# Expert phase: TensorE weight addressing from a precomputed per-slot start table, with loads hoisted and shared between the up and down projections

A Trainium2 kernel in raw Bass, reviewed for correctness before it was run.

## The reference

~~~python
import numpy as np
import jax
import jax.numpy as jnp
def _softmax(x, axis=-1):
    return jax.nn.softmax(x, axis=axis)
def _gelu(x):
    return jax.nn.gelu(x, approximate=True)
def _silu(x):
    return jax.nn.silu(x)
def _sigmoid(x):
    return jax.nn.sigmoid(x)
def _layernorm(x, axis=-1, eps=1e-05):
    m = jnp.mean(x, axis=axis, keepdims=True)
    v = jnp.var(x, axis=axis, keepdims=True)
    return (x - m) / jnp.sqrt(v + eps)
def _scatter_add(tgt, idx, src, axis=0):
    return tgt.at[idx].add(src)
def _segment_sum(src, seg, n):
    return jax.ops.segment_sum(src, seg, n)
kernel_name = 'mk_conv_attn_hybrid_d2_conv_nchw512_r4_80571e'
def setup_inputs(seed: int=0):
    np.random.seed(seed)
    _w = jnp.asarray
    def _rec_inputs():
        import jax
        import jax.numpy as jnp
        _gk = jax.random.key(seed)
        x = -0.0002928 + 1 * jax.random.normal(jax.random.fold_in(_gk, 1), (8, 128, 32, 32), jnp.float32)
        return x
    x = _rec_inputs()
    def _L0_conv_setup():
        import jax, jax.numpy as jnp
        import numpy as np
        NUM_HEADS = 8
        HEAD_DIM = 16
        SCALE = HEAD_DIM ** (-0.5)
        key = jax.random.key(seed)
        k_x, k_wp, k_bp, k_wo, k_bo = jax.random.split(key, 5)
        C = 128
        inner = NUM_HEADS * HEAD_DIM
        return {'x': jax.random.normal(k_x, (8, C, 32, 32), dtype=jnp.float32), 'w_proj': jax.random.normal(k_wp, (C, 3 * inner), dtype=jnp.float32) * C ** (-0.5), 'b_proj': jax.random.normal(k_bp, (3 * inner,), dtype=jnp.float32) * 0.02, 'w_out': jax.random.normal(k_wo, (inner, C), dtype=jnp.float32) * inner ** (-0.5), 'b_out': jax.random.normal(k_bo, (C,), dtype=jnp.float32) * 0.02}
    _L0_conv_all = _L0_conv_setup()
    _L0_conv_in = {k: v for k, v in _L0_conv_all.items() if k in ('w_proj', 'b_proj', 'w_out', 'b_out')}
    del _L0_conv_all
    def _L1_attn_setup():
        import jax, jax.numpy as jnp
        import numpy as np
        Q_THRESH = 0.25
        K_THRESH = 0.25
        V_THRESH = 0.3
        MASK_THRESH = 0.1
        NEG_INF = -1000000000.0
        def _spike(u, threshold):
            return (u >= threshold).astype(u.dtype)
        key = jax.random.key(seed)
        k1, k2, k3, k4 = jax.random.split(key, 4)
        B, L, D = (4, 1024, 128)
        x_seq = jax.random.normal(k1, (B, L, D), dtype=jnp.float32)
        Wq = jax.random.normal(k2, (D, D), dtype=jnp.float32) / np.sqrt(D)
        Wk = jax.random.normal(k3, (D, D), dtype=jnp.float32) / np.sqrt(D)
        Wv = jax.random.normal(k4, (D, D), dtype=jnp.float32) / np.sqrt(D)
        return {'x_seq': x_seq, 'Wq': Wq, 'Wk': Wk, 'Wv': Wv}
    _L1_attn_all = _L1_attn_setup()
    _L1_attn_in = {k: v for k, v in _L1_attn_all.items() if k in ('Wq', 'Wk', 'Wv')}
    del _L1_attn_all
    def _L1_ffn_setup():
        import jax, jax.numpy as jnp
        import numpy as np
        E, D, H = (8, 128, 512)
        B, N = (8, 128)
        key = jax.random.key(seed)
        ks = jax.random.split(key, 4)
        def init(k, shape, fan_in):
            return jax.random.normal(k, shape, jnp.float32) * (1.0 / np.sqrt(fan_in))
        return {'x': jax.random.normal(ks[0], (B, N, D), jnp.float32), 'Wr': init(ks[1], (D, E), D), 'br': jnp.zeros((E,), jnp.float32), 'W1': init(ks[2], (E, D, H), D), 'b1': jnp.zeros((E, H), jnp.float32), 'W2': init(ks[3], (E, H, D), H), 'b2': jnp.zeros((E, D), jnp.float32)}
    _L1_ffn_all = _L1_ffn_setup()
    _L1_ffn_in = {k: v for k, v in _L1_ffn_all.items() if k in ('Wr', 'br', 'W1', 'b1', 'W2', 'b2')}
    del _L1_ffn_all
    return {'x': x, 'L0_conv_w_proj': _L0_conv_in['w_proj'], 'L0_conv_b_proj': _L0_conv_in['b_proj'], 'L0_conv_w_out': _L0_conv_in['w_out'], 'L0_conv_b_out': _L0_conv_in['b_out'], 'L1_attn_Wq': _L1_attn_in['Wq'], 'L1_attn_Wk': _L1_attn_in['Wk'], 'L1_attn_Wv': _L1_attn_in['Wv'], 'L1_ffn_Wr': _L1_ffn_in['Wr'], 'L1_ffn_br': _L1_ffn_in['br'], 'L1_ffn_W1': _L1_ffn_in['W1'], 'L1_ffn_b1': _L1_ffn_in['b1'], 'L1_ffn_W2': _L1_ffn_in['W2'], 'L1_ffn_b2': _L1_ffn_in['b2']}
def reference(x, L0_conv_w_proj, L0_conv_b_proj, L0_conv_w_out, L0_conv_b_out, L1_attn_Wq, L1_attn_Wk, L1_attn_Wv, L1_ffn_Wr, L1_ffn_br, L1_ffn_W1, L1_ffn_b1, L1_ffn_W2, L1_ffn_b2):
    import jax
    import jax.numpy as jnp
    def _L0_conv_ref(x, w_proj, b_proj, w_out, b_out):
        import jax, jax.numpy as jnp
        import numpy as np
        NUM_HEADS = 8
        HEAD_DIM = 16
        SCALE = HEAD_DIM ** (-0.5)
        B, C, H, W = x.shape
        N = H * W
        tokens = x.reshape(B, C, N).transpose(0, 2, 1)
        qkv = (tokens @ w_proj + b_proj).reshape(B, N, NUM_HEADS, 3 * HEAD_DIM)
        q, k, v = jnp.split(qkv, 3, axis=-1)
        attn = jnp.einsum('bihd,bjhd->bijh', q, k) * SCALE
        attn = jax.nn.softmax(attn, axis=2)
        res = jnp.einsum('bijh,bjhd->bihd', attn, v).reshape(B, N, NUM_HEADS * HEAD_DIM)
        out = res @ w_out + b_out + tokens
        return out.transpose(0, 2, 1).reshape(B, C, H, W)
    def _L1_attn_ref(x_seq, Wq, Wk, Wv):
        import jax, jax.numpy as jnp
        import numpy as np
        Q_THRESH = 0.25
        K_THRESH = 0.25
        V_THRESH = 0.3
        MASK_THRESH = 0.1
        NEG_INF = -1000000000.0
        def _spike(u, threshold):
            return (u >= threshold).astype(u.dtype)
        B, L, D = x_seq.shape
        u_q = jnp.einsum('bld,ed->ble', x_seq, Wq)
        u_k = jnp.einsum('bld,ed->ble', x_seq, Wk)
        u_v = jnp.einsum('bld,ed->ble', x_seq, Wv)
        s_q = _spike(u_q, Q_THRESH)
        s_k = _spike(u_k, K_THRESH)
        s_v = _spike(u_v, V_THRESH)
        score = jnp.einsum('bld,bmd->blm', s_q, s_k)
        causal = jnp.triu(jnp.ones((L, L), dtype=bool), k=1)
        score = jnp.where(causal, NEG_INF, score)
        router_mask = (score > MASK_THRESH).astype(x_seq.dtype)
        out_spike = jnp.einsum('blm,bmd->bld', router_mask, s_v)
        return out_spike
    def _L1_ffn_ref(x, Wr, br, W1, b1, W2, b2):
        import jax, jax.numpy as jnp
        import numpy as np
        E, D, H = (8, 128, 512)
        B, N = (8, 128)
        b, n, d = x.shape
        xt = x.reshape(-1, d)
        route_prob = jax.nn.softmax(xt.astype(jnp.float32) @ Wr + br, axis=-1)
        routes = jnp.argmax(route_prob, axis=-1)
        p_max = jnp.max(route_prob, axis=-1)
        def expert_step(acc, inp):
            w1, bb1, w2, bb2, e = inp
            h = jax.nn.gelu(xt @ w1 + bb1, approximate=False)
            y = h @ w2 + bb2
            return (acc + y * (routes == e)[:, None].astype(y.dtype), None)
        out, _ = jax.lax.scan(expert_step, jnp.zeros_like(xt), (W1, b1, W2, b2, jnp.arange(E)))
        out = out * (p_max / jax.lax.stop_gradient(p_max))[:, None]
        return out.reshape(b, n, d)
    def _gn(v, G=32, eps=1e-05):
        B_, C_, H_, W_ = v.shape
        g = v.reshape(B_, G, C_ // G, H_, W_)
        m = jnp.mean(g, axis=(2, 3, 4), keepdims=True)
        s = jnp.var(g, axis=(2, 3, 4), keepdims=True)
        return ((g - m) / jnp.sqrt(s + eps)).reshape(v.shape)
    def _ln_c(v, eps=1e-06):
        m = jnp.mean(v, axis=1, keepdims=True)
        s = jnp.var(v, axis=1, keepdims=True)
        return (v - m) / jnp.sqrt(s + eps)
    def _ln_t(v, eps=1e-05):
        m = jnp.mean(v, axis=-1, keepdims=True)
        s = jnp.var(v, axis=-1, keepdims=True)
        return (v - m) / jnp.sqrt(s + eps)
    def _to_tokens(v):
        B_, C_, H_, W_ = v.shape
        return v.reshape(B_, C_, H_ * W_).transpose(0, 2, 1)
    def _from_tokens(t, like):
        B_, C_, H_, W_ = like.shape
        return t.transpose(0, 2, 1).reshape(B_, C_, H_, W_)
    x = _L0_conv_ref(x, L0_conv_w_proj, L0_conv_b_proj, L0_conv_w_out, L0_conv_b_out)
    t = _to_tokens(x)
    t = t + _L1_attn_ref(_ln_t(t), L1_attn_Wq, L1_attn_Wk, L1_attn_Wv)
    t = t + _L1_ffn_ref(_ln_t(t), L1_ffn_Wr, L1_ffn_br, L1_ffn_W1, L1_ffn_b1, L1_ffn_W2, L1_ffn_b2)
    x = _from_tokens(t, x)
    return x
_drawn_inputs = setup_inputs
def setup_inputs(seed=0):
    import zlib
    import numpy as np
    out = dict(_drawn_inputs(seed))
    spreads = {'L1_ffn_br': (0.0, 0.8), 'L1_ffn_b1': (0.0, 2.0), 'L1_ffn_b2': (0.0, 2.0)}
    factors = {'L1_ffn_Wr': 8.0, 'L1_ffn_W1': 8.0, 'L1_ffn_W2': 8.0}
    for name, (base, spread) in spreads.items():
        noise = np.random.default_rng([zlib.crc32(name.encode()), seed]).standard_normal(out[name].shape)
        drawn = base * np.exp(spread * noise) if base else spread * noise
        out[name] = jnp.asarray(drawn.astype(out[name].dtype))
    for name, factor in factors.items():
        out[name] = (out[name] * factor).astype(out[name].dtype)
    return out
~~~

## The kernel before

This version passed the check below.

Parts that the change does not touch are left out, as marked.

~~~python
import concourse.bass as bass
from concourse import mybir
from contextlib import ExitStack
F32 = mybir.dt.float32
BF16 = mybir.dt.bfloat16
I32 = mybir.dt.int32
U32 = mybir.dt.uint32
ALU = mybir.AluOpType
ACT = mybir.ActivationFunctionType
AX = mybir.AxisListType
B, C, N = 8, 128, 1024
HEADS, DH = 8, 16
G = 2
HG = HEADS // G
GROWS = HG * DH
P = 128
KT = N // P
HALF = N // 2
TILES = B * KT
QK_SCALE = DH ** -0.5
Q_THRESH, K_THRESH, V_THRESH, MASK_THRESH = 0.25, 0.25, 0.3, 0.1
LN_EPS = 1e-5
E, HID = 8, 512
HC = HID // P
HB = B // 2
HT = HB * KT
SLOTS = HT + E - 1
TERMS = [(0, 0), (0, 1), (0, 2), (1, 0), (1, 1), (2, 0)]
KROWS = DH * len(TERMS)
MROWS = 2
RUNS = [(0, 3), (1, 2), (2, 1)]
STACK_DMAS = len(TERMS) + len(RUNS)
BANKS_A = 6
ITEMS = KT * 2 * HG
KEYS = 2 * G
RING_KINDS = ("score", "v", "proj", "max", "mrow", "sums", "spread", "out")
V_AT, PROJ_AT, SUMS_AT, SPREAD_AT, OUT_AT = 3, 4, 9, 14, 18
MAX_FROM, MAX_OVER, LAST_ROW_AT = 1, 57, 60
# ... lines 39 to 47 left out
LAST_ROW = [("mrow", (HG - 1, 0)), ("mrow", (HG - 1, 1))]
def finish_jobs(g):
# ... lines 50 to 52 left out
    return jobs
def step_list(key, first=False, project=True, ahead=True):
    g = key % G
    side = []
# ... lines 57 to 80 left out
START = first_list()
BODY = step_list(1) + step_list(2) + step_list(3) + step_list(0)
BEFORE_LAST = step_list(1) + step_list(2, project=False)
END = last_list()
# ... lines 85 to 88 left out
LOOPS = B // 2 - 1
R0, RB = ring_uses(START), ring_uses(BODY)
R_END = R0 + LOOPS * RB + ring_uses(BEFORE_LAST)
# ... lines 92 to 102 left out
def wait_emptied(eng, s_empty, b, uses):
# ... lines 104 to 107 left out
    for n in latest.values():
        bank, count = emptied(b, n)
        eng.wait_ge(s_empty[bank], count)
def attention_kernel(nc, sb, psum, sem, x, w_proj, b_proj, w_out, b_out, t_all, ident, identb, parts_dram):
    xp = [sb(f"xp{i}", [P, N], F32) for i in range(2)]
# ... lines 113 to 157 left out
    FIRST_NUMBERS = ({3: -1, 0: 0}, {3: -1, 0: 0}, {3: -1, 0: 0})
    W_DMAS = 2 * (1 + G) + 2 * G
    N_CONST = 1 + G + 3
    N_PERM = 3
    SUM_ROW = DH
    PARTS_DMAS = 2 * G
# ... lines 164 to 180 left out
    with nc.Block() as block:
        @block.sync
        def _(sp):
            sp.dma_start(xp[0][:, :], x[0]).then_inc(s_xp[0], 16)
            b_parts = b_proj.rearrange("(g h t d) -> t g d h", g=G, h=HG, t=3)
            for s in range(2):
                sp.dma_start(w_raw[s][:, :].rearrange("c (h d) -> c h d", d=DH), w_part(s)).then_inc(s_w, 16)
                for g in range(G):
                    sp.dma_start(b_qk[s][g * HG * DH:(g + 1) * HG * DH, :], b_parts[s, g].unsqueeze(2),
                                 allow_slow_non_contiguous=True).then_inc(s_w, 16)
            for g in range(G):
                heads = slice(g * HG, (g + 1) * HG)
# ... lines 193 to 254 left out
        def _(pool):
            pool.memset(ident[:, :], 0.0).then_inc(s_gp, 1)
            pool.memset(identb[:, :], 0.0).then_inc(s_gp, 1)
            pool.memset(pick[:, :], 0.0).then_inc(s_gp, 1)
# ... lines 259 to 280 left out
        def _(pe):
            def run(i, base, jobs, steps):
# ... lines 283 to 285 left out
                for key, kind, args in jobs:
                    g, nxt = key % G, (key + 1) % KEYS
                    if kind in ("pv", "last_pv"):
# ... lines 289 to 295 left out
                        for h in range(HG):
                            mm = pe.matmul(outT[half][32 * h:32 * h + 32, :], v_sb[gg][:, kt, h, :],
                                           probs[:, kt % 2, h, half * HALF:(half + 1) * HALF],
                                           start=(kt == 0), stop=(kt == KT - 1))
                        mm.then_inc(s_pv, 1)
                        continue
                    needs = [n - BANKS_A]
# ... lines 303 to 354 left out
                    elif kind == "out":
                        if args[0] == 0:
                            pe.wait_ge(s_xr, batch_of[key] * 16)
                        for q in range(2):
# ... lines 359 to 362 left out
                            mm = pe.matmul(dst, xr[:, tok], ident[:, :], start=False, stop=True)
                    mm.then_inc(s_fill, 1)
                    n += 1
            pe.sem_inc(s_pv, 4)
# ... lines 367 to 420 left out
        def _(dve):
            def run(i, base, jobs, steps):
                step_of, batch_of, _ = steps
                n, before = base - 1, None
                for key, kind, args in jobs:
# ... lines 426 to 441 left out
                    elif kind == "max":
# ... lines 443 to 445 left out
                        if qt == KT - 1 and half == 1:
# ... lines 447 to 450 left out
                            dve.tensor_scalar(m_parts[:, h, :, 0], m_all[:, :], -1.0, None,
                                              ALU.mult).then_inc(s_mcol, 1)
                            dve.wait_ge(s_mcol, done * 2 + 2)
                            dve.scalar_tensor_tensor(out=m_parts[:, h, :, 1], in0=m_all[:, :], scalar=-1.0,
# ... lines 455 to 461 left out
                    elif kind == "spread":
                        half = args[0]
                        dve.tensor_tensor(o_n[(key + 1) % G][:, half * HALF:(half + 1) * HALF], o_sb[:, half, :], ps[:, :],
                                          ALU.mult).then_inc(s_empty[bank], 1)
                    elif kind == "out":
                        first = batch_of[key] * KT + (args[0] * 2 - KT)
# ... lines 468 to 472 left out
            for s in range(2):
                dve.tensor_copy(w_qk[s][:, :].rearrange("c (g d h) -> c g h d", g=G, d=DH),
                                w_raw[s][:, :].rearrange("c (g h d) -> c g h d", g=G, d=DH)).then_inc(s_perm, 1)
            dve.tensor_scalar(b_q[:, :], b_qk[0][:, :], QK_SCALE, None, ALU.mult).then_inc(s_perm, 1)
            dve.wait_ge(s_const, N_CONST)
            run(0, 0, START, FIRST_NUMBERS)
# ... lines 479 to 482 left out
            run(0, R_END, END, numbers(LOOPS))
def tile_of(ap, n):
    return ap[:, bass.ds(n, 1), :].rearrange("p a s -> p (a s)")
def token_statistics(nc, sb, sem, t_all, h):
    stats = sb("stats", [P, HT, 6], F32)
    mv = sb("mv", [P, HT, 2], F32)
# ... lines 489 to 492 left out
    with nc.Block() as block:
        @block.vector
        def _(dve):
            with dve.Fori(0, HB) as b:
                for k in range(KT):
                    dve.bn_stats(tile_of(stats, b * KT + k), tile_of(t_all, b * KT + (h * HT + k))).then_inc(s_stat, 1)
            dve.wait_ge(s_stat, HT)
            for k in range(HT):
                last = dve.bn_aggr(mv[:, k, :], stats[:, k, :])
            last.then_inc(s_stat, 1)
            dve.wait_ge(s_stat, HT + 1)
            dve.tensor_scalar(std[:, :], mv[:, :, 1], LN_EPS, None, ALU.add).then_inc(s_stat, 1)
            dve.wait_ge(s_std, 1)
            dve.reciprocal(rstd[:, :], std[:, :])
# ... lines 507 to 510 left out
    return mv, rstd
def normalise(eng, out, t_all, mv, rstd, h, n):
    return eng.tensor_scalar(out, tile_of(t_all, n + h * HT), mv[:, bass.ds(n, 1), 0], rstd[:, bass.ds(n, 1)],
                             ALU.subtract, ALU.mult)
BANKS = 8
MASKS = [(m, lo, min(lo + HALF, N)) for m in range(KT) for lo in range(m * P, N, HALF)]
TURN_SPIKE = [("turn", (j,)) for j in range(2)] + [("spike", (s, half)) for s in range(2) for half in range(2)]
SPIKE_V = [("spike_v", (j,)) for j in range(2)]
COUNT = [("count", (j,)) for j in range(4)]
MASK = [("mask", m) for m in MASKS]
SPIKE_FIRST = TURN_SPIKE + SPIKE_V
SPIKE_BODY = MASK + TURN_SPIKE + COUNT + SPIKE_V
SPIKE_LAST = MASK + COUNT
assert len(SPIKE_FIRST) == BANKS and len(SPIKE_BODY) % BANKS == 0
def spike_use(b, n):
    return n % BANKS, b * (len(SPIKE_BODY) // BANKS) + (BANKS + n) // BANKS
def spike_kernel(nc, sb, psum, sem, h, w_t, wq, wk, wv, t_all, mv, rstd, ident, sync_too, gpsimd_too):
    w_raw = sb("w_raw", [P, 3, C], F32)
    z = sb("z", [P, KT, C], F32)
# ... lines 530 to 542 left out
    with nc.Block() as block:
# ... lines 544 to 557 left out
        def _(pe):
            if h == 0:
                pe.wait_ge(s_w, 48)
                for n in range(3):
                    mm = pe.transpose(bank[0][:, n * C:(n + 1) * C], w_raw[:, n, :], ident[:, :])
                mm.then_inc(s_wt, 1)
                pe.wait_ge(s_wc, 1)
            def use(b, n, kind, args, tiles):
# ... lines 566 to 596 left out
                elif kind == "count":
                    for q in range(2):
                        l = args[0] * 2 + q
                        for m in range(l + 1):
                            mm = pe.matmul(out[:, q * C:(q + 1) * C], mask[:, m, l * P:(l + 1) * P],
                                           spikes_v[:, m, :], start=(m == 0), stop=(m == l))
                mm.then_inc(s_fill, 1)
            for n, (kind, args) in enumerate(SPIKE_FIRST):
                use(0, n - BANKS, kind, args, KT)
# ... lines 606 to 626 left out
        def _(dve):
            def normalise_batch(b):
                for k in range(KT):
                    normalise(dve, z[:, k, :], t_all, mv, rstd, h, b * KT + k).then_inc(s_z, 1)
            def use(b, n, kind, args):
                i, emptied = spike_use(b, n)
                if kind == "turn":
                    return
                dve.wait_ge(s_fill, b * len(SPIKE_BODY) + (BANKS + n + 1))
                ps = bank[i]
                if kind == "spike":
                    s, half = args
                    dve.tensor_scalar(spikes[s][:, half * HALF:(half + 1) * HALF], ps[:, :], (Q_THRESH, K_THRESH)[s],
                                      None, ALU.is_ge).then_inc(s_empty[i], 1)
                elif kind == "spike_v":
                    dve.tensor_scalar(spikes_v[:, args[0] * 4:args[0] * 4 + 4, :],
                                      ps[:, :].rearrange("p (q c) -> p q c", c=C), V_THRESH, None,
                                      ALU.is_ge).then_inc(s_empty[i], 1)
                elif kind == "mask":
                    m, lo, hi = args
                    at = lo
                    if lo == m * P:
                        last = dve.scalar_tensor_tensor(out=mask[:, m, lo:lo + P], in0=ps[:, 0:P], scalar=MASK_THRESH,
                                                        in1=causal[:, :], op0=ALU.is_gt, op1=ALU.mult)
                        at = lo + P
                    if at < hi:
                        last = dve.tensor_scalar(mask[:, m, at:hi], ps[:, at - lo:hi - lo], MASK_THRESH, None, ALU.is_gt)
                    last.then_inc(s_empty[i], 1)
                elif kind == "count":
                    tiles = t_all[:, bass.ds(b * KT + (h * HT + args[0] * 2), 2), :]
                    dve.tensor_tensor(tiles, tiles, ps[:, 0:2 * C].rearrange("p (q c) -> p q c", c=C),
                                      ALU.add).then_inc(s_empty[i], 1)
            dve.wait_ge(s_c, 2)
            normalise_batch(0)
            for n, (kind, args) in enumerate(SPIKE_FIRST):
                use(0, n - BANKS, kind, args)
            with dve.Fori(0, HB - 1) as b:
                normalise_batch(b + 1)
                for n, (kind, args) in enumerate(SPIKE_BODY):
                    use(b, n, kind, args)
            for n, (kind, args) in enumerate(SPIKE_LAST):
                use(HB - 1, n, kind, args)
def routing_kernel(nc, sb, psum, sem, h, wr, br, t_all, z_all, mv, rstd, ident, pos, slot_expert, gain):
    w_r = sb("w_r", [P, E], F32)
    b_r = sb("b_r", [P, E], F32)
    zt = sb("r_zt", [P, 2, HALF], F32)
    before = sb("before", [P, P], BF16)
    ones = sb("ones", [P, P], BF16)
    rank = sb("rank", [P, E], F32)
    slot_no = sb("slot_no", [P, SLOTS], F32)
    logit = sb("logit", [P, HT, E], F32)
    prob = sb("prob", [P, HT, E], F32)
    work = sb("work", [P, HT, E], F32)
    chosen = sb("chosen", [P, HT, E], BF16)
    col = [sb(f"col{i}", [P, HT], F32) for i in range(6)]
    keep = sb("keep", [P, E, HT], F32)
    count = sb("count", [P, E, HT], F32)
    upto = sb("upto", [P, E, HT], F32)
    total = sb("total", [P, E], F32)
    total_i = sb("total_i", [P, E], I32)
    tiles_i = sb("tiles_i", [P, E], I32)
    tiles_e = sb("tiles_e", [P, E], F32)
    end_e = sb("end_e", [P, E], F32)
    base_e = sb("base_e", [P, E], F32)
    ones_e = sb("ones_e", [P, E], F32)
    past = sb("past", [P, SLOTS, E], F32)
    slot_f = sb("slot_f", [P, SLOTS], F32)
    ps_t = [psum(f"r_turn{i}", [P, HALF], F32) for i in range(2)]
    ps_logit = psum("ps_logit", [P, HT * E], F32)
    ps_before = psum("ps_before", [P, HT * E], F32)
    ps_count = psum("ps_count", [P, HT * E], F32)
    s_w = sem("r_w")
    s_c = sem("r_c")
# ... lines 700 to 708 left out
    DVE_CONST = 2
    with nc.Block() as block:
        @block.sync
        def _(sp):
            sp.dma_start(w_r[:, :], wr).then_inc(s_w, 16)
            sp.dma_start(b_r[:, :], br.partition_broadcast(P)).then_inc(s_w, 16)
        @block.gpsimd
        def _(pool):
# ... lines 717 to 721 left out
            pool.iota(rank[:, :], [[-1, E]], base=E, channel_multiplier=0,
                      allow_small_or_imprecise_dtypes=True).then_inc(s_c, 1)
            pool.iota(slot_no[:, :], [[1, SLOTS]], base=0, channel_multiplier=0,
                      allow_small_or_imprecise_dtypes=True).then_inc(s_c, 1)
            pool.wait_ge(s_c, 7)
            pool.affine_select(out=before[:, :], in_=before[:, :], compare_op=ALU.is_gt, fill=0.0, base=0,
                               pattern=[[1, P]], channel_multiplier=-1).then_inc(s_c, 1)
        @block.tensor
        def _(pe):
            pe.wait_ge(s_w, 32)
            for b in range(HB):
                pe.wait_ge(s_z, b * KT + KT)
                for j in range(2):
                    for q in range(4):
                        mm = pe.transpose(ps_t[j][:, q * P:(q + 1) * P], z_all[:, h * HT + b * KT + 4 * j + q, :], ident[:, :])
                    mm.then_inc(s_turn, 1)
                for j in range(2):
                    pe.wait_ge(s_zt, b * 2 + (j + 1))
                    for q in range(4):
                        t = b * KT + 4 * j + q
                        mm = pe.matmul(ps_logit[:, t * E:(t + 1) * E], zt[:, j, q * P:(q + 1) * P], w_r[:, :],
                                       start=True, stop=True)
                mm.then_inc(s_logit, 1)
            pe.wait_ge(s_chosen, 1)
            pe.wait_ge(s_c, 8)
            flat = chosen[:, :, :].rearrange("p t e -> p (t e)")
            pe.matmul(ps_before[:, :], before[:, :], flat, start=True, stop=True).then_inc(s_sum, 1)
            pe.matmul(ps_count[:, :], ones[:, :], flat, start=True, stop=True).then_inc(s_sum, 1)
        @block.scalar
        def _(act):
# ... lines 752 to 758 left out
        def _(dve):
# ... lines 760 to 764 left out
            def over_e(column):
                return column.unsqueeze(2).broadcast_to([P, HT, E])
            with dve.Fori(0, HB) as b:
                for k in range(KT):
                    normalise(dve, tile_of(z_all, b * KT + (h * HT + k)), t_all, mv, rstd, h, b * KT + k).then_inc(s_z, 1)
            dve.wait_ge(s_w, 32)
            dve.wait_ge(s_c, 8)
# ... lines 772 to 778 left out
            step(dve.reciprocal(col[2][:, :], col[1][:, :]))
            step(dve.tensor_tensor(work[:, :, :], prob[:, :, :], over_e(col[2][:, :]), ALU.mult))
            step(dve.tensor_reduce(col[3][:, :], work[:, :, :], AX.X, ALU.max))
            step(dve.reciprocal(col[4][:, :], col[3][:, :]))
            step(dve.tensor_tensor(gain[:, h * HT:(h + 1) * HT], col[3][:, :], col[4][:, :], ALU.mult))
            step(dve.tensor_tensor(prob[:, :, :], work[:, :, :], over_e(col[3][:, :]), ALU.is_ge))
            step(dve.tensor_tensor(work[:, :, :], prob[:, :, :], rank[:, :].unsqueeze(1).broadcast_to([P, HT, E]),
                                   ALU.mult))
            step(dve.tensor_reduce(col[5][:, :], work[:, :, :], AX.X, ALU.max))
            dve.tensor_tensor(chosen[:, :, :], work[:, :, :], over_e(col[5][:, :]), ALU.is_ge).then_inc(s_chosen, 1)
            dve.wait_ge(s_sum, 2)
            step(dve.tensor_copy(count[:, :, :], ps_count[:, :].rearrange("p (t e) -> p e t", e=E)))
            step(dve.tensor_tensor_scan(upto[:, :, :].rearrange("p e t -> p (e t)"),
                                        keep[:, :, :].rearrange("p e t -> p (e t)"),
                                        count[:, :, :].rearrange("p e t -> p (e t)"), 0.0, ALU.mult, ALU.add))
            step(dve.tensor_scalar(total_i[:, :], upto[:, :, HT - 1], float(P - 1), None, ALU.add))
            step(dve.tensor_scalar(tiles_i[:, :], total_i[:, :], 7, None, ALU.arith_shift_right))
            step(dve.tensor_copy(tiles_e[:, :], tiles_i[:, :]))
            step(dve.tensor_tensor_scan(end_e[:, :], ones_e[:, :], tiles_e[:, :], 0.0, ALU.mult, ALU.add))
            step(dve.tensor_tensor(total[:, :], end_e[:, :], tiles_e[:, :], ALU.subtract))
            step(dve.tensor_scalar(base_e[:, :], total[:, :], float(P), None, ALU.mult))
            step(dve.tensor_tensor(upto[:, :, :], upto[:, :, :], count[:, :, :], ALU.subtract))
            step(dve.tensor_tensor(count[:, :, :], upto[:, :, :], base_e[:, :].unsqueeze(2).broadcast_to([P, E, HT]),
                                   ALU.add))
            step(dve.tensor_tensor(upto[:, :, :], count[:, :, :], ps_before[:, :].rearrange("p (t e) -> p e t", e=E),
                                   ALU.add))
            step(dve.tensor_tensor(work[:, :, :], upto[:, :, :].rearrange("p e t -> p t e"), chosen[:, :, :], ALU.mult))
            step(dve.tensor_reduce(col[0][:, :], work[:, :, :], AX.X, ALU.add))
            step(dve.tensor_copy(pos[:, h * HT:(h + 1) * HT], col[0][:, :]))
            step(dve.tensor_tensor(past[:, :, :], slot_no[:, :].unsqueeze(2).broadcast_to([P, SLOTS, E]),
                                   end_e[:, :].unsqueeze(1).broadcast_to([P, SLOTS, E]), ALU.is_ge))
            step(dve.tensor_reduce(slot_f[:, :], past[:, :, :], AX.X, ALU.add))
            step(dve.tensor_scalar(slot_expert[:, h, :], slot_f[:, :], float(E - 1), None, ALU.min))
def expert_kernel(nc, sb, psum, sem, h, weights, s_ew, s_sent, ident, slot_expert, rows_in, rows_out, gpsimd_too):
    w1_sb, b1_sb, w2_sb, b2_sb = weights
    RING = 4
    x_in = sb("x_in", [P, RING, C], F32)
    xt = sb("xt", [P, 2, P], F32)
    hid_b = sb("hid_b", [P, 2, HID], F32)
    hid = sb("hid", [P, 2, HID], F32)
    hid_t = sb("hid_t", [P, 2, HID], F32)
    y = sb("y", [P, RING, C], F32)
    ps_x = [psum(f"ps_x{i}", [P, HALF], F32) for i in range(2)]
    ps_h = [psum(f"ps_h{i}", [P, HALF], F32) for i in range(2)]
    ps_t = [psum(f"ps_t{i}", [P, HALF], F32) for i in range(2)]
    ps_y = [psum(f"ps_y{i}", [P, HALF], F32) for i in range(2)]
    s_x = [sem(f"e_x{i}") for i in range(RING)]
    s_turn = sem("e_turn")
    s_xt = sem("e_xt")
    s_up = sem("e_up")
    s_bias = sem("e_bias")
    s_gelu = sem("e_gelu")
    s_ht = sem("e_ht")
    s_htc = sem("e_htc")
    s_down = sem("e_down")
    s_y = sem("e_y")
    s_st = [sem(f"e_st{i}") for i in range(RING)]
    AHEAD = 7
    assert (SLOTS - AHEAD) % RING == 0
    def rounds(i, n):
        return i + n // RING
    with nc.Block() as block:
        @block.sync
        def _(sp):
            def row(s):
                return s * P if isinstance(s, int) else sp.snap(s * P)
            def load(s, r, turned=None):
                first = row(s)
                if turned is not None:
                    sp.wait_ge(s_turn, turned)
                sp.dma_start(x_in[:, r, :], rows_in[bass.ds(first, P), :]).then_inc(s_x[r], 16)
            def store(s, r):
                first = row(s)
                sp.wait_ge(s_y, s + 1)
                sp.dma_start(rows_out[bass.ds(first, P), :], y[:, r, :]).then_inc(s_st[r], 16)
            sp.wait_ge(s_sent[h], 16 * HT)
            for s in range(RING):
                load(s, s)
            for s in range(1, AHEAD):
                load(s + 3, (s + 3) % RING, s)
                if s >= 3:
                    store(s - 3, (s - 3) % RING)
            with sp.Fori(0, (SLOTS - AHEAD) // RING - 1) as i:
                for j in range(RING):
                    n = AHEAD + j
                    load(i * RING + (n + 3), (n + 3) % RING, i * RING + n)
                    store(i * RING + (n - 3), (n - 3) % RING)
            for s in range(SLOTS - RING, SLOTS):
                if s + 3 <= SLOTS:
                    load(s + 3, (s + 3) % RING, s)
                store(s - 3, (s - 3) % RING)
            for s in range(SLOTS - 3, SLOTS):
                store(s, s % RING)
            for r in range(RING):
                sp.wait_ge(s_st[r], 16 * len(range(r, SLOTS, RING)))
        @block.gpsimd
        def _(pool):
            gpsimd_too(pool)
        @block.tensor
        def _(pe):
            def turn(s, n, i):
                pe.wait_ge(s_x[n % RING], rounds(i, n) * 16 + 16)
                if n >= 2:
                    pe.wait_ge(s_xt, s - 1)
                pe.transpose(ps_x[n % 2][:, 0:P], x_in[:, n % RING, :], ident[:, :]).then_inc(s_turn, 1)
            def up(s, n):
                e = pe.value_load(slot_expert[0:1, h, bass.ds(s, 1)], min_val=0, max_val=E - 1)
                pe.wait_ge(s_xt, s + 1)
                if n >= 2:
                    pe.wait_ge(s_bias, s - 1)
                pe.matmul(ps_h[n % 2][:, :], xt[:, n % 2, :], tile_of(w1_sb, e), start=True, stop=True).then_inc(s_up, 1)
            def hidden_turn(s, n):
                pe.wait_ge(s_gelu, s + 1)
                if n >= 2:
                    pe.wait_ge(s_htc, s - 1)
                for k in range(HC):
                    mm = pe.transpose(ps_t[n % 2][:, k * P:(k + 1) * P], hid[:, n % 2, k * P:(k + 1) * P], ident[:, :])
                mm.then_inc(s_ht, 1)
            def down(s, n):
                e = pe.value_load(slot_expert[0:1, h, bass.ds(s, 1)], min_val=0, max_val=E - 1)
                pe.wait_ge(s_htc, s + 1)
                if n >= 2:
                    pe.wait_ge(s_y, s - 1)
                w = w2_sb[:, bass.ds(e, 1), :, :].rearrange("p a k c -> p (a k) c")
                for k in range(HC):
                    mm = pe.matmul(ps_y[n % 2][:, 0:C], hid_t[:, n % 2, k * P:(k + 1) * P], w[:, k, :],
                                   start=(k == 0), stop=(k == HC - 1))
                mm.then_inc(s_down, 1)
            pe.wait_ge(s_ew, 64)
            turn(0, 0, 0)
            up(0, 0)
            turn(1, 1, 0)
            def body(s, n, i):
                up(s, n)
                turn(s + 1, n + 1, i)
                hidden_turn(s - 1, n - 1)
                if n >= 2:
                    down(s - 2, n - 2)
            for s in range(1, AHEAD):
                body(s, s, 0)
            with pe.Fori(0, (SLOTS - AHEAD) // RING) as i:
                for j in range(RING):
                    body(i * RING + (AHEAD + j), AHEAD + j, i)
            s = SLOTS - 1
            hidden_turn(s, s)
            down(s - 1, s - 1)
            down(s, s)
        @block.scalar
        def _(act):
            def copy_xt(s, n):
                act.wait_ge(s_turn, s + 1)
                if n >= 2:
                    act.wait_ge(s_up, s - 1)
                act.activation(xt[:, n % 2, :], ps_x[n % 2][:, 0:P], ACT.Copy).then_inc(s_xt, 1)
            def gelu(s, n):
                act.wait_ge(s_bias, s + 1)
                if n >= 2:
                    act.wait_ge(s_ht, s - 1)
                act.activation(hid[:, n % 2, :], hid_b[:, n % 2, :], ACT.Gelu).then_inc(s_gelu, 1)
            copy_xt(0, 0)
            copy_xt(1, 1)
            gelu(0, 0)
            def body(s, n):
                copy_xt(s + 1, n + 1)
                gelu(s, n)
            for s in range(1, AHEAD):
                body(s, s)
            with act.Fori(0, (SLOTS - AHEAD) // RING) as i:
                for j in range(RING):
                    body(i * RING + (AHEAD + j), AHEAD + j)
        @block.vector
        def _(dve):
            def bias(s, n):
                e = dve.value_load(slot_expert[0:1, h, bass.ds(s, 1)], min_val=0, max_val=E - 1)
                dve.wait_ge(s_up, s + 1)
                if n >= 2:
                    dve.wait_ge(s_gelu, s - 1)
                dve.tensor_tensor(hid_b[:, n % 2, :], ps_h[n % 2][:, :], tile_of(b1_sb, e), ALU.add).then_inc(s_bias, 1)
            def copy_ht(s, n):
                dve.wait_ge(s_ht, s + 1)
                if n >= 2:
                    dve.wait_ge(s_down, s - 1)
                dve.tensor_copy(hid_t[:, n % 2, :], ps_t[n % 2][:, :]).then_inc(s_htc, 1)
            def result(s, n, i):
                e = dve.value_load(slot_expert[0:1, h, bass.ds(s, 1)], min_val=0, max_val=E - 1)
                dve.wait_ge(s_down, s + 1)
                if n >= RING:
                    dve.wait_ge(s_st[n % RING], rounds(i, n) * 16)
                dve.tensor_tensor(y[:, n % RING, :], ps_y[n % 2][:, 0:C], tile_of(b2_sb, e), ALU.add).then_inc(s_y, 1)
            dve.wait_ge(s_ew, 64)
            bias(0, 0)
            def body(s, n, i):
                bias(s, n)
                copy_ht(s - 1, n - 1)
# ... lines 973 to 982 left out
            result(s, s, 0)
def scatter(pool, h, z_all, pos, rows_in, s_sent):
    for t in range(h * HT, (h + 1) * HT):
        pool.indirect_dma_start(rows_in[h], bass.IndirectOffsetOnAxis(ap=pos[:, t:t + 1], axis=0),
                                z_all[:, t, :], None).then_inc(s_sent[h], 16)
def gather(pool, h, z_all, pos, rows_out, s_sent, s_back):
    pool.wait_ge(s_sent[h], 16 * HT)
    for t in range(h * HT, (h + 1) * HT):
        pool.indirect_dma_start(z_all[:, t, :], None, rows_out[h],
                                bass.IndirectOffsetOnAxis(ap=pos[:, t:t + 1], axis=0)).then_inc(s_back[t // KT], 16)
def result_kernel(nc, sb, psum, sem, z_all, t_all, gain, ident, out, s_back, gpsimd_too):
    RING = 4
# ... lines 995 to 1000 left out
    with nc.Block() as block:
# ... lines 1002 to 1005 left out
        def _(dve):
            for t in range(TILES):
                dve.wait_ge(s_back[t // KT], 16 * KT)
                dve.scalar_tensor_tensor(out=t_all[:, t, :], in0=z_all[:, t, :], scalar=gain[:, t:t + 1],
                                         in1=t_all[:, t, :], op0=ALU.mult, op1=ALU.add).then_inc(s_add, 1)
        @block.tensor
        def _(pe):
            for n in range(2 * B):
# ... lines 1014 to 1016 left out
                for q in range(4):
                    mm = pe.transpose(ps[n % RING][:, q * P:(q + 1) * P], t_all[:, 4 * n + q, :], ident[:, :])
                mm.then_inc(s_ot, 1)
        @block.scalar
        def _(act):
# ... lines 1022 to 1031 left out
                             out_t[:, n % RING, :]).then_inc(s_out[n % RING], 16)
            for r in range(RING):
                sp.wait_ge(s_out[r], 16 * len(range(r, 2 * B, RING)))
def build(nc, x, w_proj, b_proj, w_out, b_out, wq, wk, wv, wr, br, w1, b1, w2, b2, out):
    rows_in = [nc.dram_tensor(f"rows_in{h}", [(SLOTS + 1) * P, C], F32).ap() for h in range(2)]
    rows_out = [nc.dram_tensor(f"rows_out{h}", [SLOTS * P, C], F32).ap() for h in range(2)]
    parts_dram = nc.dram_tensor("parts_dram", [2, G, 3, GROWS, N], BF16).ap()
    def allocators(ctx, tag=""):
        return (lambda n, s, d: ctx.enter_context(nc.sbuf_tensor(n + tag, s, d)),
                lambda n, s, d: ctx.enter_context(nc.psum_tensor(n + tag, s, d)),
                lambda n: ctx.enter_context(nc.semaphore(n + tag)))
    with ExitStack() as top:
        sb, _, sem = allocators(top)
        t_all = sb("t_all", [P, TILES, C], F32)
        ident = sb("ident", [P, P], F32)
        identb = sb("identb", [P, P], BF16)
        with ExitStack() as ctx:
            attention_kernel(nc, *allocators(ctx), x, w_proj, b_proj, w_out, b_out, t_all, ident, identb, parts_dram)
        zeros = sb("zeros", [P, C], F32)
        w_t = sb("w_t", [P, 3, C], F32)
        z_all = sb("z_all", [P, TILES, C], F32)
        pos = sb("pos", [P, TILES], U32)
        gain = sb("gain", [P, TILES], F32)
        slot_expert = sb("slot_expert", [P, 2, SLOTS], I32)
        w1_sb = sb("w1_sb", [P, E, HID], F32)
        w2_sb = sb("w2_sb", [P, E, HC, C], F32)
        b1_sb = sb("b1_sb", [P, E, HID], F32)
        b2_sb = sb("b2_sb", [P, E, C], F32)
        s_ew = sem("e_w")
        s_clear = sem("e_clear")
        s_zero = sem("e_zero")
        s_sent = [sem(f"e_sent{h}") for h in range(2)]
        s_back = [sem(f"e_back{b}") for b in range(B)]
        def clear_and_load(sp):
            sp.wait_ge(s_clear, 1)
            for h in range(2):
                sp.dma_start(rows_in[h].rearrange("(s p) c -> p s c", p=P),
                             zeros[:, :].unsqueeze(1).broadcast_to([P, SLOTS + 1, C])).then_inc(s_zero, 16)
            sp.dma_start(w1_sb[:, :, :], w1.rearrange("e c h -> c e h")).then_inc(s_ew, 16)
            sp.dma_start(w2_sb[:, :, :, :], w2.rearrange("e (k p) c -> p e k c", p=P)).then_inc(s_ew, 16)
            sp.dma_start(b1_sb[:, :, :], b1.partition_broadcast(P)).then_inc(s_ew, 16)
            sp.dma_start(b2_sb[:, :, :], b2.partition_broadcast(P)).then_inc(s_ew, 16)
        def clear_zeros(pool):
            pool.memset(zeros[:, :], 0.0).then_inc(s_clear, 1)
        def send_first(pool):
            pool.wait_ge(s_zero, 32)
            scatter(pool, 0, z_all, pos, rows_in, s_sent)
        for h in range(2):
            with ExitStack() as ctx:
                mv, rstd = token_statistics(nc, *allocators(ctx, f"_a{h}")[::2], t_all, h)
                spike_kernel(nc, *allocators(ctx, f"_{h}"), h, w_t, wq, wk, wv, t_all, mv, rstd, ident,
                             clear_and_load if h == 0 else lambda sp: None, send_first if h else clear_zeros)
            with ExitStack() as ctx:
                mv, rstd = token_statistics(nc, *allocators(ctx, f"_b{h}")[::2], t_all, h)
                routing_kernel(nc, *allocators(ctx, f"_{h}"), h, wr, br, t_all, z_all, mv, rstd, ident, pos, slot_expert, gain)
        with ExitStack() as ctx:
            expert_kernel(nc, *allocators(ctx, "_0"), 0, (w1_sb, b1_sb, w2_sb, b2_sb), s_ew, s_sent, ident, slot_expert,
                          rows_in[0], rows_out[0], lambda pool: scatter(pool, 1, z_all, pos, rows_in, s_sent))
        with ExitStack() as ctx:
            expert_kernel(nc, *allocators(ctx, "_1"), 1, (w1_sb, b1_sb, w2_sb, b2_sb), s_ew, s_sent, ident, slot_expert,
                          rows_in[1], rows_out[1], lambda pool: gather(pool, 0, z_all, pos, rows_out, s_sent, s_back))
        with ExitStack() as ctx:
            result_kernel(nc, *allocators(ctx), z_all, t_all, gain, ident, out, s_back,
                          lambda pool: gather(pool, 1, z_all, pos, rows_out, s_sent, s_back))
_INS = ['x', 'L0_conv_w_proj', 'L0_conv_b_proj', 'L0_conv_w_out', 'L0_conv_b_out', 'L1_attn_Wq', 'L1_attn_Wk',
        'L1_attn_Wv', 'L1_ffn_Wr', 'L1_ffn_br', 'L1_ffn_W1', 'L1_ffn_b1', 'L1_ffn_W2', 'L1_ffn_b2']
def kernel(**inputs):
    import numpy as _np
    import concourse.bacc as _bacc
    from concourse.bass_utils import run_bass_kernel_spmd as _run
    nc = _bacc.Bacc("TRN2", target_bir_lowering=False, num_devices=1)
    arrays, args = {}, []
    for name in _INS:
        a = _np.ascontiguousarray(inputs[name])
        if name == 'x':
            a = a.reshape(B, C, N)
        arrays[f"in_{name}"] = a
        args.append(nc.dram_tensor(f"in_{name}", a.shape, mybir.dt.from_np(a.dtype), kind="ExternalInput").ap())
    args.append(nc.dram_tensor("out_0", (B, C, N), F32, kind="ExternalOutput").ap())
    build(nc, *args)
    r = _run(nc, [arrays], core_ids=[0])
    return r.results[0]["out_0"].reshape(B, C, 32, 32)
~~~

## The change

The routing phase now writes a second table, `slot_start`, which holds for each slot the expert number times `HID`. TensorE loads that element offset and uses it directly against flattened views of both weight tensors, because one expert takes 512 elements per partition in each. A group of slots is emitted by `bodies`, which loads the next slot's offset right after the current up projection and keeps it for the down projection two slots later. This should shorten TensorE's register work and take the loads off its critical path.

~~~diff
--- before.py
+++ after.py
@@ -665,9 +665,9 @@
                 for n, (kind, args) in enumerate(SPIKE_BODY):
                     use(b, n, kind, args)
             for n, (kind, args) in enumerate(SPIKE_LAST):
                 use(HB - 1, n, kind, args)
-def routing_kernel(nc, sb, psum, sem, h, wr, br, t_all, z_all, mv, rstd, ident, pos, slot_expert, gain):
+def routing_kernel(nc, sb, psum, sem, h, wr, br, t_all, z_all, mv, rstd, ident, pos, slot_expert, slot_start, gain):
     w_r = sb("w_r", [P, E], F32)
     b_r = sb("b_r", [P, E], F32)
     zt = sb("r_zt", [P, 2, HALF], F32)
     before = sb("before", [P, P], BF16)
@@ -807,11 +807,14 @@
             step(dve.tensor_copy(pos[:, h * HT:(h + 1) * HT], col[0][:, :]))
             step(dve.tensor_tensor(past[:, :, :], slot_no[:, :].unsqueeze(2).broadcast_to([P, SLOTS, E]),
                                    end_e[:, :].unsqueeze(1).broadcast_to([P, SLOTS, E]), ALU.is_ge))
             step(dve.tensor_reduce(slot_f[:, :], past[:, :, :], AX.X, ALU.add))
-            step(dve.tensor_scalar(slot_expert[:, h, :], slot_f[:, :], float(E - 1), None, ALU.min))
-def expert_kernel(nc, sb, psum, sem, h, weights, s_ew, s_sent, ident, slot_expert, rows_in, rows_out, gpsimd_too):
+            dve.tensor_scalar(slot_expert[:, h, :], slot_f[:, :], float(E - 1), None, ALU.min)
+            step(dve.tensor_scalar(slot_start[:, h, :], slot_f[:, :], float(E - 1), float(HID), ALU.min, ALU.mult))
+def expert_kernel(nc, sb, psum, sem, h, weights, s_ew, s_sent, ident, slot_expert, slot_start, rows_in, rows_out, gpsimd_too):
     w1_sb, b1_sb, w2_sb, b2_sb = weights
+    w1_flat = w1_sb[:, :, :].rearrange("p e n -> p (e n)")
+    w2_flat = w2_sb[:, :, :, :].rearrange("p e k c -> p (e k c)")
     RING = 4
     x_in = sb("x_in", [P, RING, C], F32)
     xt = sb("xt", [P, 2, P], F32)
     hid_b = sb("hid_b", [P, 2, HID], F32)
@@ -880,50 +883,54 @@
                 pe.wait_ge(s_x[n % RING], rounds(i, n) * 16 + 16)
                 if n >= 2:
                     pe.wait_ge(s_xt, s - 1)
                 pe.transpose(ps_x[n % 2][:, 0:P], x_in[:, n % RING, :], ident[:, :]).then_inc(s_turn, 1)
-            def up(s, n):
-                e = pe.value_load(slot_expert[0:1, h, bass.ds(s, 1)], min_val=0, max_val=E - 1)
+            def start_of(s):
+                return pe.value_load(slot_start[0:1, h, bass.ds(s, 1)], min_val=0, max_val=(E - 1) * HID)
+            def up(s, n, start):
                 pe.wait_ge(s_xt, s + 1)
                 if n >= 2:
                     pe.wait_ge(s_bias, s - 1)
-                pe.matmul(ps_h[n % 2][:, :], xt[:, n % 2, :], tile_of(w1_sb, e), start=True, stop=True).then_inc(s_up, 1)
+                pe.matmul(ps_h[n % 2][:, :], xt[:, n % 2, :], w1_flat[:, bass.ds(start, HID)],
+                          start=True, stop=True).then_inc(s_up, 1)
             def hidden_turn(s, n):
                 pe.wait_ge(s_gelu, s + 1)
                 if n >= 2:
                     pe.wait_ge(s_htc, s - 1)
                 for k in range(HC):
                     mm = pe.transpose(ps_t[n % 2][:, k * P:(k + 1) * P], hid[:, n % 2, k * P:(k + 1) * P], ident[:, :])
                 mm.then_inc(s_ht, 1)
-            def down(s, n):
-                e = pe.value_load(slot_expert[0:1, h, bass.ds(s, 1)], min_val=0, max_val=E - 1)
+            def down(s, n, start):
                 pe.wait_ge(s_htc, s + 1)
                 if n >= 2:
                     pe.wait_ge(s_y, s - 1)
-                w = w2_sb[:, bass.ds(e, 1), :, :].rearrange("p a k c -> p (a k) c")
                 for k in range(HC):
-                    mm = pe.matmul(ps_y[n % 2][:, 0:C], hid_t[:, n % 2, k * P:(k + 1) * P], w[:, k, :],
-                                   start=(k == 0), stop=(k == HC - 1))
+                    mm = pe.matmul(ps_y[n % 2][:, 0:C], hid_t[:, n % 2, k * P:(k + 1) * P],
+                                   w2_flat[:, bass.ds(start + k * C, C)], start=(k == 0), stop=(k == HC - 1))
                 mm.then_inc(s_down, 1)
             pe.wait_ge(s_ew, 64)
             turn(0, 0, 0)
-            up(0, 0)
+            up(0, 0, start_of(0))
             turn(1, 1, 0)
-            def body(s, n, i):
-                up(s, n)
-                turn(s + 1, n + 1, i)
-                hidden_turn(s - 1, n - 1)
-                if n >= 2:
-                    down(s - 2, n - 2)
-            for s in range(1, AHEAD):
-                body(s, s, 0)
+            def bodies(s, n, i, count):
+                start = {0: start_of(s)}
+                for j in range(count):
+                    up(s + j, n + j, start[j])
+                    if j + 1 < count:
+                        start[j + 1] = start_of(s + (j + 1))
+                    if n + j >= 2 and j < 2:
+                        start[j - 2] = start_of(s + (j - 2))
+                    turn(s + (j + 1), n + (j + 1), i)
+                    hidden_turn(s + (j - 1), n + (j - 1))
+                    if n + j >= 2:
+                        down(s + (j - 2), n + (j - 2), start[j - 2])
+            bodies(1, 1, 0, AHEAD - 1)
             with pe.Fori(0, (SLOTS - AHEAD) // RING) as i:
-                for j in range(RING):
-                    body(i * RING + (AHEAD + j), AHEAD + j, i)
+                bodies(i * RING + AHEAD, AHEAD, i, RING)
             s = SLOTS - 1
             hidden_turn(s, s)
-            down(s - 1, s - 1)
-            down(s, s)
+            down(s - 1, s - 1, start_of(s - 1))
+            down(s, s, start_of(s))
         @block.scalar
         def _(act):
             def copy_xt(s, n):
                 act.wait_ge(s_turn, s + 1)
@@ -1052,8 +1059,9 @@
         z_all = sb("z_all", [P, TILES, C], F32)
         pos = sb("pos", [P, TILES], U32)
         gain = sb("gain", [P, TILES], F32)
         slot_expert = sb("slot_expert", [P, 2, SLOTS], I32)
+        slot_start = sb("slot_start", [P, 2, SLOTS], I32)
         w1_sb = sb("w1_sb", [P, E, HID], F32)
         w2_sb = sb("w2_sb", [P, E, HC, C], F32)
         b1_sb = sb("b1_sb", [P, E, HID], F32)
         b2_sb = sb("b2_sb", [P, E, C], F32)
@@ -1082,14 +1090,14 @@
                 spike_kernel(nc, *allocators(ctx, f"_{h}"), h, w_t, wq, wk, wv, t_all, mv, rstd, ident,
                              clear_and_load if h == 0 else lambda sp: None, send_first if h else clear_zeros)
             with ExitStack() as ctx:
                 mv, rstd = token_statistics(nc, *allocators(ctx, f"_b{h}")[::2], t_all, h)
-                routing_kernel(nc, *allocators(ctx, f"_{h}"), h, wr, br, t_all, z_all, mv, rstd, ident, pos, slot_expert, gain)
+                routing_kernel(nc, *allocators(ctx, f"_{h}"), h, wr, br, t_all, z_all, mv, rstd, ident, pos, slot_expert, slot_start, gain)
         with ExitStack() as ctx:
-            expert_kernel(nc, *allocators(ctx, "_0"), 0, (w1_sb, b1_sb, w2_sb, b2_sb), s_ew, s_sent, ident, slot_expert,
+            expert_kernel(nc, *allocators(ctx, "_0"), 0, (w1_sb, b1_sb, w2_sb, b2_sb), s_ew, s_sent, ident, slot_expert, slot_start,
                           rows_in[0], rows_out[0], lambda pool: scatter(pool, 1, z_all, pos, rows_in, s_sent))
         with ExitStack() as ctx:
-            expert_kernel(nc, *allocators(ctx, "_1"), 1, (w1_sb, b1_sb, w2_sb, b2_sb), s_ew, s_sent, ident, slot_expert,
+            expert_kernel(nc, *allocators(ctx, "_1"), 1, (w1_sb, b1_sb, w2_sb, b2_sb), s_ew, s_sent, ident, slot_expert, slot_start,
                           rows_in[1], rows_out[1], lambda pool: gather(pool, 0, z_all, pos, rows_out, s_sent, s_back))
         with ExitStack() as ctx:
             result_kernel(nc, *allocators(ctx), z_all, t_all, gain, ident, out, s_back,
                           lambda pool: gather(pool, 1, z_all, pos, rows_out, s_sent, s_back))
~~~

## The check

The check is the build for the chip, then a run in the instruction-level simulator with its race detector on. The run must end, and the outputs must be finite and agree with the reference within bounds. The ways it can end:

A. it passes
B. a data race: two accesses to the same memory (SBUF, PSUM or DRAM) that nothing orders, a PSUM bank conflict among them
C. a semaphore race: a wait that different increments can meet, or an increment or clear that is not ordered with a wait and can change what the wait sees
D. deadlock or hang: instructions wait on each other for ever, whether the build finds the cycle, the simulator stops, or the run times out
E. NaN or inf turns up in an output or on the way
F. wrong values: finite, but they differ from the reference by more than the check allows
G. a read of memory that was never written or still holds another tile's data, or an access out of bounds
H. the build refuses the kernel: no space, an operand or instruction that the hardware rules do not allow, or a check of the builder such as low-precision accumulation
I. the chip stops the program with an error

## The review, before the run

**Table values.** `slot_start` is min(slot_f, 7) times 512, so it lies in 0..3584. These values are exact in fp32 and in the I32 output. `w1_flat` merges `e n` with expert stride 512. `w2_flat` merges `e k c` with expert stride 4·128 = 512, so one offset serves both.

**Bounds.** The last w1 slice ends at 3584 + 512 = 4096. The last w2 slice ends at 3584 + 384 + 128 = 4096. Both views have 4096 columns, and `max_val=(E - 1) * HID` gives the builder the same bound.

**DVE ordering of the two tables.** The `slot_expert` write lost its `step`. Both final `tensor_scalar` instructions read only `slot_f`, which the preceding `step` completed, and they write different tensors. The later one still increments and is waited for, so the step count is unchanged. An unmarked DVE write followed by a marked one is already relied on in `mask` (the diagonal `scalar_tensor_tensor`, then `last.then_inc`) and in the `bn_aggr` loop.

**Cross-engine ordering.** TensorE reads `slot_start` in a later `nc.Block`. `slot_expert` was read by TensorE and VectorE across the same block boundaries before. Both halves of the table are written before the first expert block, and nothing writes them later.

**Unrolled part, `bodies(1, 1, 0, 6)`.**
- j=0 loads slots 1 and 2 and has no down projection.
- j=1 loads slots 3 and 0, the latter as `start[-1]`, then runs down(0).
- j=2..5 run down(1..4) with `start[0..3]`, which hold slots 1..4.
- No key is missing, and the last up is slot 6.

**Loop, 8 trips, s = 4i+7.**
- j=0 uses `start[-2]` (slot s−2) and j=1 uses `start[-1]` (slot s−1).
- j=2 and j=3 use `start[0]` and `start[1]`, which are slots s and s+1.
- Down therefore runs 5..36 and the tail does 37 and 38. Up runs 7..38.
- Table indices run from 5 to 38, inside 39. Every value used in a trip is loaded in that trip, so none is carried over the back edge.

**Semaphore counts and deadlock.** The TensorE order remains up, turn, hidden_turn, down, with the same arguments. `turn(s + (j + 1), n + (j + 1), i)` gives the same `rounds` as before; for example n=8 waits for 16(i+2)+16 on `s_x[0]`. The final turn still reads slot 39, which the extra block of `rows_in` covers. Moving register loads adds no wait and no increment.

**Buffers reused.** The guards on `ps_x`, `ps_h`, `ps_t`, `ps_y`, `xt`, `hid` and `hid_t` are unchanged semaphore waits on use s−2. They do not depend on how long the register loads took, so a faster TensorE is still held. The eight PSUM tensors of one bank each are unchanged. Each four-matmul down group still starts at k=0 and stops at k=3 in its own bank, so accumulation is the same.

**Weights.** `pe.wait_ge(s_ew, 64)` still precedes every weight read.

**Space.** The new table takes 2·39·4 = 312 bytes per partition. The long-lived tensors total about 119 KiB, well under the roughly 208 KiB usable that the Trainium skill's "SBUF — State Buffer" page gives. The added size keeps fp32 alignment.

**Numerics.** The operands and their order are identical, so results should match the previous version.

**Least trusted place.** Register life on TensorE in `bodies` deserves the least trust. Offsets now live from one up to the down two slots later, so about four loaded values are live beside the loop counter and the address temporaries. There are fewer loads in total than before: 16 emitted against 22 per expert block. Register allocation would have to be tight for this to be refused. The sum `start + k * C` on a loaded value is also new, but it is the same arithmetic already done on loop values.

Chances: A 91%, B 2%, C 1%, D 1%, E 0.5%, F 1.5%, G 1%, H 1.5%, I 0.5%.

Forecast: A

## The result

The version passed the check.

## Why

**Offset unit.** `w1_flat` merges `p e n` and `w2_flat` merges `p e k c`. One expert takes 512 elements in the first and 4·128 = 512 in the second, so a single offset serves both. The table is written by `float(E - 1), float(HID), ALU.min, ALU.mult`, which gives multiples of 512 from 0 to 3584. The last slices, `bass.ds(start, HID)` and `bass.ds(start + k * C, C)` with k = 3, both end at 4096, the width of the views. Scaling by `C` instead would have stayed in bounds and picked wrong weights, so only the comparison of values would have caught it.

**Which slot's offset reaches `down`.** `down(s + (j - 2), ...)` takes `start[j - 2]`, so key and slot must agree.
- In `bodies(1, 1, 0, AHEAD - 1)`, j = 0 runs no down. Then j = 1 loads slot 0 as `start[-1]`, and j = 2 to 5 use slots 1 to 4, loaded for the ups.
- In the loop there are (39 − 7)/4 = 8 trips with s = 4i + 7. Here j = 0 and 1 reload slots s − 2 and s − 1, and j = 2 and 3 use slots s and s + 1 from the same trip.
- Ups cover 0 to 38. Downs cover 0 to 4, then 5 to 36, then 37 and 38 in the tail.

Each trip loads every offset that it uses; the reloads of slots s − 2 and s − 1 are under `if n + j >= 2 and j < 2`. Handing the emitter's last two values on from the unrolled part, with no reload, would have given each trip's first two downs offsets fixed before the loop. Dropping `n + j >= 2` would have asked for slot −1 in the unrolled part.

**Order of the table writes.** Both final `tensor_scalar` lines read `slot_f`, which a preceding `step` produced. They write different tensors, so neither depends on the other. Of the two tables TensorE now reads only `slot_start`, whose write has a `step`. `slot_expert` is read by VectorE, which wrote it, in a later `nc.Block`. The detector reported no race.

**Semaphores and reuse.** TensorE still emits up, turn, hidden_turn, down with the same slot numbers. No wait or increment was added. Guards such as `pe.wait_ge(s_bias, s - 1)` and `pe.wait_ge(s_y, s - 1)` hold the two-deep buffers whatever time the loads take.

**Register life.** An offset that is not reloaded now lives from its load to the down two slots after its up. TensorE's emitted loads fall from 22 to 16 per expert block. The build accepted it.

**What the evidence does not settle.** The version before and this version both passed, so no run isolates any one line. The body of `step` and what a block boundary emits are not printed. It is therefore open whether the boundary, a later wait or in-order completion is what covers the unmarked `slot_expert` write. How close register use came to its limit, and whether TensorE became faster, are not shown. The slips named above were not run.

## On a chip

The Trainium skill's "VectorE: DVE Perf Modes" page warns that a read by the same engine directly after its own write can be stale without a semaphore. The unmarked write of `slot_expert` is not read directly: the marked instruction after it and, for either half, at least one further block with VectorE work come before the `value_load` that reads it. What a block boundary adds is not printed, and the page's measurements do not include a `value_load`. The gain in TensorE time is not shown either, since the check does not judge speed.

## The review in hindsight

The forecast of A was right. The deciding step was the count of keys and slots: no down in the first unrolled step, `start[-1]` as slot 0 in the next, and in the loop two reloads followed by two offsets from the same trip. The conclusion "none is carried over the back edge" closed the likeliest way to get wrong weights. The equal expert stride of 512 in both views closed the other, and the ends at 4096 ruled out an access out of bounds.

Two points were thinner than they read. The space line adds the 312-byte table to the long-lived tensors only. The per-phase buffers, such as about 17 KiB in `expert_kernel`, share the same budget and were not added, although the margin is wide there. The DVE ordering line argues from the precedents in `mask` and the `bn_aggr` loop, but did not say that after the change only VectorE reads `slot_expert`. That narrows the exposure of the unmarked write, though a read by the same engine still needs something to order it.

## What to carry to other kernels

When a value loaded in a loop is kept for a later pipeline stage, list for each emitted step the slot whose value it holds. Check that each slot-dependent value a trip of a real loop uses is loaded within that trip, or is updated on every trip if it is carried over. When one offset replaces an index into two tensors, check that both strides per index equal the unit of the offset and that the largest slice ends no later than the view's width. When an increment is dropped from a write, find every reader of that tensor and what orders each one.
